# A change to a kernel

A Trainium2 kernel in Tile for eight cores. Each change is traced through the code before it is run; then its result is given, and at the end why.

## The inputs

From the reference program:

~~~python
kernel_name = 'mk_decoder_postln_d1_seqx_r4_5d1401'
~~~

The reference program's inputs, by name, type and shape, before any split over the cores:

~~~text
x: bfloat16 [32, 112, 256]
ctx_1024: bfloat16 [32, 375, 256]
L0_attn_Wq: bfloat16 [256, 256]
L0_attn_bq: bfloat16 [256]
L0_attn_Wk: bfloat16 [256, 256]
L0_attn_bk: bfloat16 [256]
L0_attn_Wv: bfloat16 [256, 256]
L0_attn_bv: bfloat16 [256]
L0_attn_Wo: bfloat16 [256, 256]
L0_attn_bo: bfloat16 [256]
L0_xattn_in_proj_weight: bfloat16 [768, 256]
L0_xattn_in_proj_bias: bfloat16 [768]
L0_xattn_out_proj_weight: bfloat16 [256, 256]
L0_xattn_out_proj_bias: bfloat16 [256]
L0_xattn_lambda_q1: bfloat16 [8]
L0_xattn_lambda_k1: bfloat16 [8]
L0_xattn_lambda_q2: bfloat16 [8]
L0_xattn_lambda_k2: bfloat16 [8]
L0_ffn_gate_w: bfloat16 [8, 256]
L0_ffn_w1: bfloat16 [8, 1024, 256]
L0_ffn_w2: bfloat16 [8, 256, 1024]
L0_ffn_w3: bfloat16 [8, 1024, 256]
~~~

## The kernel

This version passes the check below.

~~~python
import numpy as np
import concourse.bass as bass
import concourse.tile as tile
from concourse import mybir
from concourse.dve_ops import TENSOR_MUL_SAT
from concourse.libnrt import PhysicalAddress, get_dma_mask_from_physical, logical_to_physical_core_id
BF = mybir.dt.bfloat16
F32 = mybir.dt.float32
ALU = mybir.AluOpType
ACT = mybir.ActivationFunctionType
AX = mybir.AxisListType
NB, T, D, S = 4, 112, 256, 375
NT = NB * T
NS = NB * S
E, F = 8, 1024
EPS = 1e-5
N_ARMS = 128
def input_shard_spec():
    m = ("core_a", "core_b", "hbm")
    return {"x": (m, None, None), "ctx_1024": (m, None, None)}
def _const_table():
    t = np.zeros((128, 4 + 2 + 128 + 128), np.float32)
    r = np.arange(128)
    for j in range(4):
        t[:, j] = (r % 32) // 8 == j
    for j in range(2):
        t[:, 4 + j] = (r % 32) // 16 == j
    t[:, 6:134] = np.eye(128)
    t[:, 134:] = np.triu(np.ones((128, 128)), 1)
    return t
def kernel(tc, ins, outs):
    nc = tc.nc
    table = nc.inline_tensor(_const_table())
    with tc.sbuf_pool(name="top", bufs=1) as top:
        flag = top.tile([1, 1], mybir.dt.int32, name="flag")
        decoder(tc, ins, outs, table, flag)
        again = nc.values_load(flag[0:1, 0:1], min_val=0, max_val=1)
        with tc.If(again > 0):
            decoder(tc, ins, outs, table, None)
def decoder(tc, ins, outs, table, flag):
    nc = tc.nc
    safe = flag is None
    x, ctx = ins["x"], ins["ctx_1024"]
    out = outs[0]
    V, A, G, PE = nc.vector, nc.scalar, nc.gpsimd, nc.tensor
    with (
        tc.sbuf_pool(name="per", bufs=1) as sp,
        tc.sbuf_pool(name="wk", bufs=2) as wk,
    ):
        at_cm = tc.sbuf_pool(name="at", bufs=1)
        at = at_cm.__enter__()
        def load_t(dst, src):
            if not safe:
                nc.sync.dma_start_transpose(out=dst, in_=src)
                return
            rows, cols = src.shape
            with tc.psum_pool(name="ld", bufs=2) as lp:
                for lo in range(0, rows, 128):
                    m = min(128, rows - lo)
                    nat = wk.tile([128, 1024], BF, name="nat", bufs=1)
                    nc.sync.dma_start(out=nat[:m, 0:cols], in_=src[lo:lo + m, :])
                    for k in range(cols // 128):
                        pt = lp.tile([128, 128], BF, name="pt")
                        PE.transpose(pt[:, :m], nat[:m, k * 128:(k + 1) * 128], ident[:m, :m])
                        V.tensor_copy(dst[:, k, lo:lo + m], pt[:, :m])
        def tload(name, src, cols):
            t = at.tile([128, 2, cols], BF, name=name)
            load_t(t[:], src)
            return t
        ident = sp.tile([128, 128], BF, name="ident")
        if safe:
            nc.gpsimd.dma_start(out=ident[:], in_=table[:, 6:134])
        xflat = x[:, :, :].flatten_outer_dims()
        cflat = ctx[:, :, :].flatten_outer_dims()
        xT = tload("xT", xflat, NT)
        WqT = tload("WqT", ins["L0_attn_Wq"][:, :], 256)
        WkT = tload("WkT", ins["L0_attn_Wk"][:, :], 256)
        WvT = tload("WvT", ins["L0_attn_Wv"][:, :], 256)
        ipT = tload("ipT", ins["L0_xattn_in_proj_weight"][:, :], 768)
        ctxT = at.tile([128, 2, 1504], BF, name="ctxT")
        load_t(ctxT[:, :, 0:1488], cflat[0:1488, :])
        WoT = tload("WoT", ins["L0_attn_Wo"][:, :], 256)
        ctail = tload("ctail", cflat[1484:1500, :], 16)
        opT = tload("opT", ins["L0_xattn_out_proj_weight"][:, :], 256)
        def expert(pool, e):
            ts = [pool.tile([128, *sh], BF, name=f"{n}T{e}") for n, sh in (("w1", (2, F)), ("w3", (2, F)), ("w2", (8, D)))]
            for t, n in zip(ts, ("w1", "w3", "w2")):
                load_t(t[:], ins["L0_ffn_" + n][e, :, :])
            return ts
        wT = [expert(sp, e) for e in range(E - 1)]
        bcol = sp.tile([128, 4, 2], BF, name="bcol")
        ipb = ins["L0_xattn_in_proj_bias"]
        nc.scalar.dma_start(out=bcol[:, 0], in_=ins["L0_attn_bq"][:].rearrange("(g p) -> p g", p=128))
        nc.scalar.dma_start(out=bcol[:, 1], in_=ins["L0_attn_bk"][:].rearrange("(g p) -> p g", p=128))
        xn = at.tile([T, NB, D], BF, name="xn")
        nc.scalar.dma_start(out=xn[:], in_=x[:, :, :].rearrange("b t d -> t b d"))
        nc.scalar.dma_start(out=bcol[:, 2:4], in_=ipb[0:512].rearrange("(j g p) -> p j g", p=128, j=2))
        brow = sp.tile([128, 4, D], BF, name="brow")
        cmask = sp.tile([128, 6], F32, name="cmask")
        nc.gpsimd.dma_start(out=cmask[:], in_=table[:, 0:6])
        nc.gpsimd.dma_start(out=brow[:, 0], in_=ins["L0_attn_bv"][:].partition_broadcast(128))
        nc.gpsimd.dma_start(out=brow[:, 2], in_=ins["L0_attn_bo"][:].partition_broadcast(128))
        if not safe:
            nc.gpsimd.dma_start(out=ident[:], in_=table[:, 6:134])
        nc.gpsimd.dma_start(out=brow[:, 1], in_=ipb[512:768].partition_broadcast(128))
        nc.gpsimd.dma_start(out=brow[:, 3], in_=ins["L0_xattn_out_proj_bias"][:].partition_broadcast(128))
        def fill(ap, v, eng=G):
            eng.memset(ap, v)
        bcf = sp.tile([128, 4, 2], F32, name="bcf")
        V.tensor_copy(bcf[:, 0:2], bcol[:, 0:2])
        V.tensor_copy(bcf[:, 2:4], bcol[:, 2:4])
        bkm = sp.tile([128, 2], F32, name="bkm")
        V.tensor_scalar(out=bkm[:], in0=cmask[:, 4:6], scalar1=bcf[:, 1, 1:2], scalar2=None, op0=ALU.mult)
        Vs = at.tile([T, NB, 16, 17], BF, name="Vs")
        Vc = at.tile([128, NB * 3, 16, 17], BF, name="Vc")
        NE = 6
        ebuf = [at.tile([128, 2 * 448 + 16], BF, name=f"eb{i}") for i in range(NE + 4)]
        qT = at.tile([128, 2, NT + 16], BF, name="qT")
        Kbd = [at.tile([128, 2, NT], BF, name=f"Kbd{g}") for g in range(2)]
        KcT = at.tile([128, 2, 1504], BF, name="KcT")
        Qbd = at.tile([128, 2, 4, NT], BF, name="Qbd")
        xres = at.tile([T, NB, D], BF, name="xres")
        x1b = at.tile([T, NB, D], BF, name="x1b")
        x1r = at.tile([T, NB, D], BF, name="x1r")
        x1T = at.tile([128, 2, NT], BF, name="x1T")
        x2b = sp.tile([128, NB, D], BF, name="x2b")
        sid = sp.tile([128, NB, E], F32, name="sid")
        x2T = sp.tile([128, 2, NT], BF, name="x2T")
        gT = sp.tile([128, 2, E], BF, name="gT")
        rall = sp.tile([T, NB, 48], F32, name="rall")
        mhalf = sp.tile([T, 1], F32, name="mhalf")
        fill(mhalf[:], -0.5)
        one = sp.tile([T, 1], F32, name="one")
        fill(one[:], 1.0)
        eps = sp.tile([T, 1], F32, name="eps")
        fill(eps[:], EPS)
        fill(qT[:, :, NT:], 0.0)
        for i in range(NE + 4):
            fill(ebuf[i][:, 896:], 0.0)
        fill(Vs[:, :, :, 16:17], 1.0)
        fill(Vc[:, :, :, 16:17], 1.0)
        fill(KcT[:, :, 1500:], 0.0)
        fill(ctxT[:, :, 1500:], 0.0)
        fill(x2b[96:], 0.0)
        fill(sid[96:], 0.0)
        ones = sp.tile([T, 128], BF, name="ones")
        fill(ones[:], 1.0)
        iota = sp.tile([128, 2 * NT], mybir.dt.float16, name="iota")
        G.iota(iota[:], pattern=[[1, 2 * NT]], base=1, channel_multiplier=0, allow_small_or_imprecise_dtypes=True)
        for b in range(NB):
            G.tensor_tensor(out=xres[:, b], in0=xn[:, b], in1=brow[:T, 2], op=ALU.add)
        ectr = [0]
        def next_e():
            t = ebuf[ectr[0] % NE]
            ectr[0] += 1
            return t
        def ln_stats(r):
            st = wk.tile([T, 6], F32, name="st", bufs=4)
            mv = wk.tile([T, 2], F32, name="mv", bufs=4)
            rs = wk.tile([T, 1], F32, name="rs", bufs=4)
            V.bn_stats(out=st[:], in_=r)
            V.bn_aggr(out=mv[:], in_=st[:])
            V.tensor_scalar(out=mv[:, 1:2], in0=mv[:, 1:2], scalar1=EPS, scalar2=None, op0=ALU.add)
            G.tensor_tensor(out=rs[:], in0=mv[:, 1:2], in1=mhalf[:], op=ALU.pow)
            return mv, rs
        def ln(r, ob):
            ln_apply(r, ob, *ln_stats(r))
        def ln_apply(r, ob, mv, rs):
            V.tensor_scalar(out=ob, in0=r, scalar1=mv[:, 0:1], scalar2=rs[:, 0:1], op0=ALU.subtract, op1=ALU.mult)
        with tc.psum_pool(name="ps", bufs=1) as pp:
            edge = [0]
            def ms(shape, dt=F32):
                if edge[0]:
                    return wide(shape, dt)
                return pp.tile(shape, dt, name="x", bufs=2)
            def wide(shape, dt=F32):
                return pp.tile(shape, dt, name="sc", bufs=3)
            def sc():
                return pp.tile([128, 2, 512], F32, name="sc", bufs=3)
            def transpose_tokens(src, dst, al=None):
                pt = (al or ms)([128, 2, T], BF)
                for k in range(2):
                    PE.transpose(pt[:, k, :], src[:, k * 128:(k + 1) * 128], ident[:T, :T])
                V.tensor_copy(dst, pt[:])
            def warm(n):
                p = sc()
                for _ in range(n):
                    PE.matmul(p[:, 0, 0:448], wz[:, 0:128], wz[:], start=True, stop=True)
            wz = at.tile([128, 448], BF, name="wz")
            V.memset(wz[:], 0.0)
            warm(8)
            pq = sc()
            for g in range(2):
                for k in range(2):
                    PE.matmul(pq[:, g, 0:NT], WqT[:, k, g * 128:(g + 1) * 128], xT[:, k, :], start=k == 0, stop=k == 1)
            for g in range(2):
                A.activation(qT[:, g, 0:NT], pq[:, g, 0:NT], ACT.Identity, bias=bcf[:, 0, g:g + 1])
            pk = [ms([128, NT]) for _ in range(2)]
            for g in range(2):
                for k in range(2):
                    PE.matmul(pk[g][:], WkT[:, k, g * 128:(g + 1) * 128], xT[:, k, :], start=k == 0, stop=k == 1)
            V.scalar_tensor_tensor(
                out=Kbd[0][:], in0=pk[0][:].unsqueeze(1).broadcast_to([128, 2, NT]), scalar=bcf[:, 1, 0:1],
                in1=cmask[:, 4:6].unsqueeze(2).broadcast_to([128, 2, NT]), op0=ALU.add, op1=ALU.mult,
            )
            for i in range(2):
                A.activation(Kbd[1][:, i], pk[1][:], ACT.Identity, bias=bkm[:, i:i + 1], scale=cmask[:, 4 + i:5 + i])
            warm(6)
            def self_scores(b):
                es = []
                for g in range(2):
                    for h2 in range(2):
                        if (g * 2 + h2) % 2 == 0:
                            e = ebuf[(b * 2 if b < 2 else NE + (b - 2) * 2) + g]
                        p = sc()
                        for q in range(2):
                            rows = slice(64 * h2 + 32 * q, 64 * h2 + 32 * q + 32)
                            PE.matmul(p[:, q, 0:224], qT[rows, g, b * T:b * T + 128], Kbd[g][rows, :, b * T:(b + 1) * T], start=True, stop=True)
                        A.activation(e[:T, h2 * 448:(h2 + 1) * 448].rearrange("p (q n) -> p q n", q=2), p[:T, :, 0:224], ACT.Exp, scale=1.0 / 16)
                    es.append(e)
                return es
            def out_proj(o, w, res, al=None, held=False):
                al = al or ms
                oT = wk.tile([128, 2, T], BF, name="oT", bufs=4)
                transpose_tokens(o, oT[:], al)
                yield 1
                p = al([T, D])
                for k in range(2):
                    PE.matmul(p[:], oT[:, k, :], w[:, k, :], start=k == 0, stop=k == 1 and not held)
                if held:
                    PE.matmul(p[:], ident[:T, :T], res, start=False, stop=True)
                    return p
                r = wk.tile([T, D], F32, name="r", bufs=4)
                V.tensor_tensor(out=r[:], in0=p[:], in1=res, op=ALU.add)
                return r
            def self_av(b, es):
                o = at.tile([T, D], BF, name=f"os{b}")
                av = pp.tile([128, 16, 17], F32, name="x", bufs=2)
                first = True
                for g in range(2):
                    for blk in range(4):
                        for j in range(2):
                            h = g * 8 + blk * 2 + j
                            off = blk * 224 + j * 112
                            PE.matmul(av[:, h], es[g][:T, off:off + 128], Vs[:, b, h, :], start=first, stop=True, skip_group_check=True)
                            first = False
                V.reciprocal(rall[:, b, 32:48], av[:T, :, 16])
                V.tensor_tensor(
                    out=o[:].rearrange("p (h d) -> p h d", d=16), in0=av[:T, :, 0:16],
                    in1=rall[:, b, 32:48].unsqueeze(2).broadcast_to([T, 16, 16]), op=ALU.mult,
                )
                return o
            def self_out(b, o, al=None):
                r = yield from out_proj(o[:], WoT, xres[:, b], al)
                mv, rs = ln_stats(r[:])
                yield -3
                ln_apply(r[:], x1b[:, b], mv, rs)
                yield 1
                transpose_tokens(x1b[:, b], x1T[:, :, b * T:(b + 1) * T], al)
                G.tensor_tensor(out=x1r[:, b], in0=x1b[:, b], in1=brow[:T, 3], op=ALU.add)
                yield 1
                p = (al or ms)([128, 2, T])
                for g in range(2):
                    for k in range(2):
                        PE.matmul(p[:, g], ipT[:, k, g * 128:(g + 1) * 128], x1T[:, k, b * T:(b + 1) * T], start=k == 0, stop=k == 1)
                for g in range(2):
                    V.scalar_tensor_tensor(
                        out=Qbd[:, g, :, b * T:(b + 1) * T],
                        in0=p[:, g].unsqueeze(1).broadcast_to([128, 4, T]), scalar=bcf[:, 2, g:g + 1],
                        in1=cmask[:, 0:4].unsqueeze(2).broadcast_to([128, 4, T]), op0=ALU.add, op1=ALU.mult,
                    )
                yield 1
            def self_v(b2):
                p = sc()
                for i in range(2):
                    b = b2 * 2 + i
                    for k in range(2):
                        PE.matmul(p[:T, i, 0:D], xT[:, k, b * T:(b + 1) * T], WvT[:, k, :], start=k == 0, stop=k == 1)
                for i in range(2):
                    V.tensor_tensor(
                        out=Vs[:, b2 * 2 + i, :, 0:16], in0=p[:T, i, 0:D].rearrange("p (h d) -> p h d", d=16),
                        in1=brow[:T, 0].rearrange("p (h d) -> p h d", d=16), op=ALU.add,
                    )
            def ctx_keys(j):
                p = sc()
                for g in range(2):
                    for k in range(2):
                        PE.matmul(p[:, g, 0:500], ipT[:, k, 256 + g * 128:256 + (g + 1) * 128], ctxT[:, k, j * 500:(j + 1) * 500], start=k == 0, stop=k == 1)
                for g in range(2):
                    A.activation(KcT[:, g, j * 500:(j + 1) * 500], p[:, g, 0:500], ACT.Identity, bias=bcf[:, 3, g:g + 1])
            def ctx_values(u):
                p = sc()
                for i in range(2):
                    for k in range(2):
                        PE.matmul(p[:, i, 0:D], ctxT[:, k, (u + i) * 125:(u + i) * 125 + 128], ipT[:, k, 512:768], start=k == 0, stop=k == 1)
                V.tensor_tensor(
                    out=Vc[:, u:u + 2, :, 0:16], in0=p[:, :, 0:D].rearrange("p i (h d) -> p i h d", d=16),
                    in1=brow[:, 1].rearrange("p (h d) -> p h d", d=16).unsqueeze(1).broadcast_to([128, 2, 16, 16]), op=ALU.add,
                )
            def run(gen):
                for _ in gen:
                    pass
            def soft_rows(p, n, scale, blocks):
                m = wk.tile([T, 1], F32, name="rs", bufs=4)
                V.tensor_reduce(out=m[:], in_=p, axis=AX.X, op=ALU.max)
                V.tensor_scalar(out=m[:], in0=m[:], scalar1=-scale, scalar2=None, op0=ALU.mult)
                e = ebuf[0]
                A.activation(e[:T, 0:n], p, ACT.Exp, bias=m[:], scale=scale)
                c = n // blocks
                pt = wide([128, 3, 128], BF)
                for i in range(blocks):
                    PE.transpose(pt[:c, i, 0:T], e[:T, i * c:(i + 1) * c], ident[:T, :T])
                et = ebuf[1][:, 0:384].rearrange("p (i t) -> p i t", i=3)
                V.tensor_copy(et[:c, 0:blocks, 0:T], pt[:c, 0:blocks, 0:T])
                return et
            def safe_self(b):
                o = at.tile([T, D], BF, name=f"os{b}")
                for h in range(16):
                    g, blk, j = h // 8, h % 8 // 2, h % 2
                    rows = slice(32 * blk, 32 * blk + 32)
                    p = wide([T, T])
                    PE.matmul(p[:], Kbd[g][rows, j, b * T:(b + 1) * T], qT[rows, g, b * T:(b + 1) * T], start=True, stop=True)
                    et = soft_rows(p[:], T, 1.0 / 16, 1)
                    av = ms([T, 17])
                    PE.matmul(av[:], et[:T, 0, 0:T], Vs[:, b, h, :], start=True, stop=True)
                    r = rall[:, b, 32 + h:33 + h]
                    V.reciprocal(r, av[:, 16:17])
                    V.tensor_scalar(out=o[:, h * 16:(h + 1) * 16], in0=av[:, 0:16], scalar1=r, scalar2=None, op0=ALU.mult)
                return o
            def safe_cross(b):
                o = ob[b] = wk.tile([T, D], BF, name="o")
                for h in range(16):
                    g, blk = h // 8, h % 8 // 2
                    rows = slice(32 * blk, 32 * blk + 32)
                    part = wk.tile([T, 16], F32, name="part")
                    for i in range(2):
                        p = wide([T, S])
                        PE.matmul(p[:], Qbd[rows, g, h % 2 * 2 + i, b * T:(b + 1) * T], KcT[rows, g, b * S:(b + 1) * S], start=True, stop=True)
                        et = soft_rows(p[:], S, 8.0 ** -0.5, 3)
                        av = ms([T, 17])
                        for c in range(3):
                            PE.matmul(av[:], et[:125, c, 0:T], Vc[:125, b * 3 + c, h, :], start=c == 0, stop=c == 2)
                        r = rall[:, b, h * 2 + i:h * 2 + i + 1]
                        V.reciprocal(r, av[:, 16:17])
                        V.tensor_tensor(out=r, in0=r, in1=cf[:T, i:i + 1], op=ALU.mult)
                        if i == 0:
                            V.tensor_scalar(out=part[:], in0=av[:, 0:16], scalar1=r, scalar2=None, op0=ALU.mult)
                        else:
                            V.scalar_tensor_tensor(out=o[:, h * 16:(h + 1) * 16], in0=av[:, 0:16], scalar=r, in1=part[:], op0=ALU.mult, op1=ALU.add)
            if safe:
                V.tensor_copy(ctxT[:, :, 1488:1500], ctail[:, :, 4:16])
                for i in range(2):
                    self_v(i)
                for i in range(3):
                    ctx_keys(i)
                for i in range(0, 12, 2):
                    ctx_values(i)
                for b in range(NB):
                    run(self_out(b, safe_self(b)))
            else:
                es = [self_scores(0)]
                self_v(0)
                es += [self_scores(1)]
                os_ = [self_av(0, es[0])]
                run(self_out(0, os_[0]))
                es += [self_scores(2), self_scores(3)]
                os_ += [self_av(1, es[1])]
                ctx_keys(0)
                ctx_values(0)
                ctx_values(2)
                self_v(1)
                os_ += [self_av(b, es[b]) for b in (2, 3)]
                ctx_keys(1)
                V.tensor_copy(ctxT[:, :, 1488:1500], ctail[:, :, 4:16])
                ctx_keys(2)
                for u in range(4, 12, 2):
                    ctx_values(u)
            gn = sp.tile([E, D], BF, name="gn")
            nc.gpsimd.dma_start(out=gn[:], in_=ins["L0_ffn_gate_w"][:, :])
            lamv = sp.tile([128, 4, 8], BF, name="lamv")
            for i, n in enumerate(("q1", "k1", "q2", "k2")):
                nc.gpsimd.dma_start(out=lamv[:, i], in_=ins["L0_xattn_lambda_" + n][:].partition_broadcast(128))
            tri = sp.tile([128, 128], BF, name="tri")
            nc.gpsimd.dma_start(out=tri[:], in_=table[:, 134:])
            lp = sp.tile([128, 2, 8], F32, name="lp")
            ls = sp.tile([128, 2], F32, name="ls")
            cf = sp.tile([128, 2], F32, name="cf")
            lv = lamv[:].rearrange("p (a b) c -> p a b c", b=2)
            V.tensor_tensor(out=lp[:], in0=lv[:, :, 0], in1=lv[:, :, 1], op=ALU.mult)
            V.tensor_reduce(out=ls[:], in_=lp[:], axis=AX.X, op=ALU.add)
            A.activation(ls[:], ls[:], ACT.Exp)
            G.memset(cf[:, 0:1], 0.8)
            V.scalar_tensor_tensor(out=cf[:, 1:2], in0=ls[:, 1:2], scalar=-0.2, in1=ls[:, 0:1], op0=ALU.add, op1=ALU.subtract)
            V.tensor_scalar(out=cf[:, 1:2], in0=cf[:, 1:2], scalar1=0.8, scalar2=None, op0=ALU.mult)
            pg = ms([128, 2, E], BF)
            for k in range(2):
                PE.transpose(pg[:, k, :], gn[:, k * 128:(k + 1) * 128], ident[:E, :E])
            V.tensor_copy(gT[:], pg[:])
            M = sp.tile([T, NB, E], BF, name="M")
            R = route_tiles(sp)
            Pe = sp.tile([128, E, 2, NT], BF, name="P")
            Pl = {0: wk.tile([128, 2, NT], BF, name="Pl")}
            def P(e, b):
                return Pe[:, e, b] if b < 2 else Pl[e][:, b - 2]
            dummy = sp.tile([T, 1], F32, name="dummy")
            io8 = sp.tile([T, 2, E], mybir.dt.uint32, name="io8")
            G.iota(io8[:], pattern=[[0, 2], [1, E]], base=0, channel_multiplier=0)
            def scores(b, g, c, h2):
                p = sc()
                for q in range(2):
                    blk = h2 * 2 + q
                    rows = slice(32 * blk, 32 * blk + 32)
                    PE.matmul(p[:, q, 0:448], KcT[rows, g, b * S + c * 125:b * S + c * 125 + 128], Qbd[rows, g, :, b * T:(b + 1) * T], start=True, stop=True)
                return p
            def exps(p):
                e = next_e()
                A.activation(e[:125, 0:896].rearrange("p (q n) -> p q n", q=2), p[:125, :, 0:448], ACT.Exp, scale=8.0 ** -0.5)
                return e
            avs, ob = {}, {}
            def values(e, b, g, c, h2):
                if c == 0 and h2 == 0:
                    avs[b, g] = pp.tile([128, 16, 17], F32, name="x", bufs=2)
                av = avs[b, g]
                for q in range(2):
                    for j in range(4):
                        h = (h2 * 2 + q) * 2 + j // 2
                        off = q * 448 + j * 112
                        PE.matmul(av[:, h * 2 + j % 2], e[:125, off:off + 128], Vc[:125, b * 3 + c, g * 8 + h, :], start=c == 0 and h2 == 0 and q == 0 and j == 0, stop=c == 2, skip_group_check=True)
                if c == 2 and h2 == 1:
                    norm(b, g, av)
            def norm(b, g, av):
                if g == 0:
                    ob[b] = wk.tile([T, D], BF, name="o")
                rr = rall[:, b, g * 16:(g + 1) * 16]
                rc = wk.tile([T, 8, 2], F32, name="rc")
                t = wk.tile([T, 16, 17], F32, name="t")
                V.tensor_copy(t[:], av[:T])
                V.reciprocal(rr, t[:, :, 16])
                V.tensor_tensor(out=rc[:], in0=rr.rearrange("p (h s) -> p h s", s=2), in1=cf[:T].unsqueeze(1).broadcast_to([T, 8, 2]), op=ALU.mult)
                t0 = t[:, :, 0:16]
                V.tensor_tensor(out=t0, in0=t0, in1=rc[:].rearrange("p h s -> p (h s)").unsqueeze(2).broadcast_to([T, 16, 16]), op=ALU.mult)
                t2 = t0.rearrange("p (h s) d -> p h s d", s=2)
                V.tensor_tensor(out=ob[b][:, g * 128:(g + 1) * 128].rearrange("p (h d) -> p h d", d=16), in0=t2[:, :, 1], in1=t2[:, :, 0], op=ALU.add)
            def cross_out(b, al=None):
                al = al or ms
                last = b == NB - 1
                yield 0 if last else 3
                r = yield from out_proj(ob[b][:], opT, x1r[:, b], al, last)
                mv, rs = ln_stats(r[:])
                yield -3
                ln_apply(r[:], x2b[:T, b], mv, rs)
                yield 1
                transpose_tokens(x2b[:T, b], x2T[:, :, b * T:(b + 1) * T], al)
                yield 1
                gs = al([T, E])
                for k in range(2):
                    PE.matmul(gs[:], x2T[:, k, b * T:(b + 1) * T], gT[:, k, :], start=k == 0, stop=k == 1)
                route_top(nc, R, b, gs, io8, M[:, b])
                yield 2
                rk = al([T, E])
                PE.matmul(rk[:], tri[:T, :T], M[:, b], start=True, stop=b == 0)
                for bb in range(b):
                    PE.matmul(rk[:], ones[:, :T], M[:, bb], start=False, stop=bb == b - 1)
                if last:
                    counts(al)
                V.scalar_tensor_tensor(out=sid[:T, b], in0=rk[:], scalar=1.0, in1=M[:, b], op0=ALU.add, op1=ALU.mult)
                yield 0
                if last:
                    V.tensor_scalar(out=cnt[:], in0=cp[0][:], scalar1=1.0, scalar2=float(NT), op0=ALU.max, op1=ALU.min)
                    for bb in (2, 3):
                        select(V, 0, bb)
                    V.tensor_copy(pf[0][:, 1:], cp[0][:])
                V.tensor_scalar(out=R["rk"][:, b], in0=rk[:], scalar1=1.0, scalar2=None, op0=ALU.add)
                if b < 2:
                    for e in range(E):
                        if e % 2 == 0:
                            yield -1
                        select(V, e, b)
            def select(eng, e, b):
                eng.tensor_scalar(out=P(e, b), in0=iota[:, 0:NT], scalar1=sid[:, b, e:e + 1], scalar2=None, op0=ALU.is_equal)
            cnt = sp.tile([128, E], mybir.dt.int32, name="cnt")
            pf = [sp.tile([128, E + 1], F32, name=f"pf{i}") for i in range(4)]
            for t in pf:
                G.memset(t[:, 0:1], 0.0)
            cp = []
            def counts(al):
                cp.append(al([128, E]))
                for b in range(NB):
                    PE.matmul(cp[0][:], ones[:], M[:, b], start=b == 0, stop=b == NB - 1)
            if safe:
                for b in range(NB):
                    safe_cross(b)
                    run(cross_out(b))
            else:
                units = [(b, g, c, h2) for b in range(NB) for g in range(2) for c in range(3) for h2 in range(2)]
                n = len(units)
                chains = []
                eng = mybir.EngineType
                with tc.manual_schedule(engines={eng.PE, eng.Activation, eng.DVE, eng.Pool}):
                    es_, done = [], 0
                    now = [0]
                    def tick():
                        now[0] += 1
                        busy = False
                        for ch in list(chains):
                            if ch[1] <= now[0] and (ch[2] or not busy):
                                busy = busy or not ch[2]
                                lag = next(ch[0], None)
                                if lag is None:
                                    chains.remove(ch)
                                else:
                                    ch[1:] = [now[0] + abs(lag), lag < 0]
                    def start(gen):
                        chains.append([gen, now[0], False])
                    def av_upto(last):
                        nonlocal done
                        while done <= last and done < n:
                            u = units[done]
                            values(es_[done], *u)
                            done += 1
                            if done % 12 == 0 and done < n:
                                start(cross_out(u[0]))
                    start(self_out(1, os_[1]))
                    start(self_out(2, os_[2]))
                    start(self_out(3, os_[3]))
                    for p in range(0, n, 2):
                        ps = [scores(*units[p]), scores(*units[p + 1])]
                        tick()
                        edge[0] = 0
                        es_ += [exps(q) for q in ps]
                        av_upto(p - 2)
                        edge[0] = done > 0 and done % 6 == 0
                        tick()
                    edge[0] = 0
                    A.activation(dummy[:], mhalf[:], ACT.Silu)
                    av_upto(n)
                    last = cross_out(NB - 1, wide)
                    while True:
                        more = next(last, None) is not None
                        for ch in list(chains):
                            if next(ch[0], None) is None:
                                chains.remove(ch)
                        if not more and not chains:
                            break
        at_cm.__exit__(None, None, None)
        late_cm = tc.sbuf_pool(name="late", bufs=1)
        late = late_cm.__enter__()
        mine = [late.tile([T, D], BF, name=f"mine{b}") for b in range(NB)]
        fsend = late.tile([16, 2], BF, name="fsend")
        fever = late.tile([16, 8, 2], BF, name="fever")
        wT.append(expert(late, E - 1))
        with tc.psum_pool(name="ps2", bufs=1) as pp:
            def sh(eng, i, dims):
                r = eng.shape_register(i)
                eng.move_shape([r], [dims])
                return r
            pr, ar, vr = {}, {}, {}
            def regs(e):
                for eng, d in ((V, vr), (PE, pr), (A, ar)):
                    d[e] = sh(eng, e, [(1, eng.value_load(cnt[0:1, e:e + 1]))])
            yc = late.tile([128, 2, 3 * NT], BF, name="yc")
            yt = [late.tile([128, 2, 512], BF, name=f"yt{i}") for i in range(2)]
            PwT = late.tile([128, 7, NT + 16], BF, name="PwT")
            every = [late.tile([T, 8, D], BF, name=f"every{b}") for b in range(NB)]
            Pw = late.tile([T, NB, 2, 2 * NT], BF, name="Pw")
            ysm = late.tile([128, 7, D], BF, name="ysm")
            off = sp.tile([128, E + 1], mybir.dt.int32, name="off")
            slot = sp.tile([T, NB, 2], F32, name="slot")
            cs = sp.tile([T, NB, E], F32, name="cs")
            z8 = sp.tile([T, NB, 2, E], F32, name="z8")
            xs = {}
            def dispatch(e, k):
                if k == 0:
                    xs[e] = late.tile([128, 2, 512], BF, name="xs", bufs=2)
                xg = pp.tile([128, 512], F32, name="xg", bufs=1)
                for b in range(NB):
                    PE.matmul(xg[:, 0:NT].shape_from_register(pr[e]), x2b[:, b, k * 128:(k + 1) * 128], P(e, b).shape_from_register(pr[e]), start=b == 0, stop=b == NB - 1)
                if k == 0 or e > 0:
                    A.activation(xs[e][:, k, 0:NT].shape_from_register(ar[e]), xg[:, 0:NT].shape_from_register(ar[e]), ACT.Copy)
                else:
                    V.tensor_copy(xs[e][:, k, 0:NT].shape_from_register(vr[e]), xg[:, 0:NT].shape_from_register(vr[e]))
            def prefix():
                for i, d in enumerate((1, 2, 4)):
                    G.tensor_copy(pf[i + 1][:, 0:d], pf[i][:, 0:d])
                    G.tensor_tensor(out=pf[i + 1][:, d:], in0=pf[i][:, d:], in1=pf[i][:, :E + 1 - d], op=ALU.add)
                G.tensor_scalar(out=off[:], in0=pf[3][:], scalar1=2.0 * NT, scalar2=None, op0=ALU.min)
                G.tensor_tensor(out=cs[:], in0=R["rk"][:], in1=pf[3][:T, 0:E].unsqueeze(1).broadcast_to([T, NB, E]), op=ALU.add)
                G.tensor_tensor(out=z8[:], in0=R["oh"][:], in1=cs[:].unsqueeze(2).broadcast_to([T, NB, 2, E]), op=ALU.mult)
            def weights(b, i):
                V.tensor_scalar(out=Pw[:, b, i], in0=iota[:T, :], scalar1=slot[:, b, i:i + 1], scalar2=R["rz"][:, b, i:i + 1], op0=ALU.is_equal, op1=ALU.mult)
                if i == 1:
                    G.tensor_tensor(out=Pw[:, b, 0], in0=Pw[:, b, 0], in1=Pw[:, b, 1], op=ALU.add)
            def weights_t(w):
                pt = pp.tile([128, NT], BF, name="xg", bufs=1)
                for b in range(NB):
                    PE.transpose(pt[:, b * T:(b + 1) * T], Pw[:, b, 0, w * 128:(w + 1) * 128], ident[:T, :T])
                A.activation(PwT[:, w, 0:NT], pt[:], ACT.Copy)
            def second(e, f, h, y):
                for d in range(2):
                    PE.matmul(y[d][:].shape_from_register(pr[e]), wT[e][2][:, f, d * 128:(d + 1) * 128], h[:].shape_from_register(pr[e]), start=f == 0, stop=f == 7)
                if f == 7:
                    t = yt[e % 2]
                    A.activation(t[:, 0, 0:NT].shape_from_register(ar[e]), y[0][:].shape_from_register(ar[e]), ACT.Copy)
                    if e == E - 1:
                        V.tensor_copy(t[:, 1, 0:NT].shape_from_register(vr[e]), y[1][:].shape_from_register(vr[e]))
                    else:
                        A.activation(t[:, 1, 0:NT].shape_from_register(ar[e]), y[1][:].shape_from_register(ar[e]), ACT.Copy)
                    o = G.value_load(off[0:1, e:e + 1], min_val=0, max_val=2 * NT)
                    G.tensor_copy(yc[:, :, bass.ds(o, NT)], t[:, :, 0:NT])
            windows = {(4, 6): 0, (5, 0): 1, (5, 6): 2, (6, 0): 3, (6, 6): 4, (7, 0): 5, (7, 3): 6}
            eng = mybir.EngineType
            with tc.manual_schedule(engines={eng.PE, eng.Activation, eng.DVE, eng.Pool}):
                regs(0)
                dispatch(0, 0)
                dispatch(0, 1)
                prefix()
                for t in yt:
                    G.memset(t[:], 0.0)
                G.memset(PwT[:, :, NT:], 0.0)
                rw = route_weights(nc, R)
                regs(1)
                pend, step, hold = [], 0, 0
                bad = wk.tile([T, 1], BF, name="bad")
                def own_flag():
                    lo, hi = (wk.tile([T, 1], F32, name=n) for n in ("lo", "hi"))
                    flat = rall[:].rearrange("p b h -> p (b h)")
                    V.memset(fsend[:], 0.0)
                    V.tensor_reduce(out=hi[:], in_=flat, axis=AX.X, op=ALU.max)
                    V.tensor_reduce(out=lo[:], in_=flat, axis=AX.X, op=ALU.min)
                    V.tensor_scalar(out=hi[:], in0=hi[:], scalar1=1.0e25, scalar2=None, op0=ALU.is_lt)
                    V.tensor_scalar(out=lo[:], in0=lo[:], scalar1=1.0e-25, scalar2=hi[:], op0=ALU.is_gt, op1=ALU.mult)
                    V.tensor_scalar(out=bad[:], in0=lo[:], scalar1=-1.0, scalar2=1.0, op0=ALU.mult, op1=ALU.add)
                def send_flag():
                    p = pp.tile([16, 1], F32, name="xg", bufs=1)
                    PE.matmul(p[:], ones[0:T, 0:16], bad[:], start=True, stop=True)
                    V.tensor_scalar(out=fsend[:, 0:1], in0=p[:], scalar1=1.0, scalar2=None, op0=ALU.min)
                for e in range(E):
                    y = [pp.tile([128, NT], F32, name=f"y{d}", bufs=1) for d in range(2)]
                    for f in range(8):
                        step += 1
                        fs = slice(f * 128, (f + 1) * 128)
                        h1 = pp.tile([128, NT], F32, name="h1", bufs=2)
                        h3 = pp.tile([128, NT], F32, name="h3", bufs=3)
                        for hh, w in ((h1, wT[e][0]), (h3, wT[e][1])):
                            for k in range(2):
                                PE.matmul(hh[:].shape_from_register(pr[e]), w[:, k, fs], xs[e][:, k, 0:NT].shape_from_register(pr[e]), start=k == 0, stop=k == 1)
                        s = late.tile([128, NT], BF, name="s", bufs=3)
                        A.activation(s[:].shape_from_register(ar[e]), h1[:].shape_from_register(ar[e]), ACT.Silu)
                        h = late.tile([128, NT], BF, name="h", bufs=7)
                        V.custom_op(TENSOR_MUL_SAT, out=h[:].shape_from_register(vr[e]), in0=s[:].shape_from_register(vr[e]), in1=h3[:].shape_from_register(vr[e]), s0=3.3e38, s1=-3.3e38)
                        pend.append((e, f, h, y))
                        for _ in range(2):
                            if len(pend) > 3 and (pend[0][1] > 0 or step >= hold):
                                if pend[0][1] == 7:
                                    hold = step + 2
                                second(*pend.pop(0))
                        if e + 1 < E:
                            if f == 0:
                                Pl[e + 1] = wk.tile([128, 2, NT], BF, name="Pl")
                                for b in (2, 3):
                                    V.tensor_scalar(out=P(e + 1, b).shape_from_register(vr[e + 1]), in0=iota[:, 0:NT].shape_from_register(vr[e + 1]), scalar1=sid[:, b, e + 1:e + 2], scalar2=None, op0=ALU.is_equal)
                            if f in (2, 4):
                                dispatch(e + 1, f // 2 - 1)
                        if e == 0:
                            next(rw, None)
                        if f == 5 and e + 2 < E:
                            regs(e + 2)
                        if (e, f) == (0, 5):
                            V.tensor_reduce(out=slot[:], in_=z8[:], axis=AX.X, op=ALU.add)
                        if f == 6 and e < NB:
                            weights(e, 0)
                        if f == 1 and 0 < e <= NB:
                            weights(e - 1, 1)
                        if (e, f) == (5, 3):
                            own_flag()
                        if (e, f) == (7, 5):
                            send_flag()
                        if (e, f) in windows:
                            weights_t(windows[e, f])
                for q in pend:
                    second(*q)
                for i in range(5):
                    warm = pp.tile([128, NT], F32, name="xg", bufs=1)
                    PE.matmul(warm[:], ident[:], PwT[:, i, 0:NT], start=True, stop=True)
                for w in range(7):
                    pt = pp.tile([128, D], BF, name=("h1", "h3")[w % 2], bufs=2 + w % 2)
                    for d in range(2):
                        PE.transpose(pt[:, d * 128:(d + 1) * 128], yc[:, d, w * 128:(w + 1) * 128], ident[:])
                    (V.tensor_copy if w % 2 else A.copy)(ysm[:, w], pt[:])
                A.activation(dummy[:], mhalf[:], ACT.Sqrt, bias=one[:])
                ps = {}
                for b in range(NB):
                    p = ps[b] = pp.tile([128, D], F32, name=("h1", "h3")[b % 2], bufs=2 + b % 2)
                    for w in range(7):
                        PE.matmul(p[:], PwT[:, w, b * T:b * T + 128], ysm[:, w], start=w == 0, stop=False)
                    PE.matmul(p[:T], ident[:T, :T], x2b[:T, b], start=False, stop=True)
                st = [wk.tile([T, 6], F32, name=f"fs{b}") for b in range(NB)]
                mv = [wk.tile([T, 2], F32, name=f"fm{b}") for b in range(NB)]
                sd = [wk.tile([T, 1], F32, name=f"fd{b}") for b in range(NB)]
                def stats(b):
                    V.bn_stats(out=st[b][:], in_=ps[b][:T])
                    V.bn_aggr(out=mv[b][:], in_=st[b][:])
                    A.activation(sd[b][:], mv[b][:, 1:2], ACT.Sqrt, bias=eps[:])
                def final(b):
                    V.reciprocal(sd[b][:], sd[b][:])
                    ln_apply(ps[b][:T], mine[b][:, 0:D], mv[b], sd[b])
                stats(0)
                for b in range(NB):
                    if b + 1 < NB:
                        stats(b + 1)
                    final(b)
            rows = out[:, :, :].rearrange("(r b) t d -> b t r d", r=8)
            if safe:
                with tc.collective(replica_groups=[list(range(8))], shared_outs=[t[:] for t in every], sems=NB) as cc:
                    for b in range(NB):
                        cc.remote_dma_broadcast_einops(every[b][:], mine[b][:], remote_sem=cc.sems[b], repeat="R p f -> S p R f")
                    for b in range(NB):
                        cc.wait_inc(cc.sems[b], 16, acquire=[every[b][:]])
                        (nc.sync if b % 2 == 0 else nc.scalar).dma_start(out=rows[b], in_=every[b][:])
            else:
                with tc.collective(replica_groups=[list(range(8))], shared_outs=[fever[:], *(t[:] for t in every)], sems=NB + 1) as cc:
                    cc.remote_dma_broadcast_einops(fever[:], fsend[:], remote_sem=cc.sems[NB], repeat="R p f -> S p R f")
                    cc.wait_inc(cc.sems[NB], 16, acquire=[fever[:]])
                    for arm in tc.SwitchCoreId([eng.Pool, eng.SP, eng.Activation], n=N_ARMS):
                        chip = arm.logical - arm.logical % 8
                        phys = [logical_to_physical_core_id(chip + r, arm.node_id_4) for r in range(8)]
                        masks = [get_dma_mask_from_physical(q, phys[0]) for q in phys]
                        to = PhysicalAddress.from_phys(phys[0])
                        me = arm.logical % 8
                        for b in range(NB):
                            cc.remote_dma(every[b][:, me], mine[b][:], remote_sem=cc.sems[b], pid=to.pnc, routing_id=to.rid, dma_engine_mask=masks[me])
                        if me == 0:
                            for b in range(NB):
                                cc.wait_inc(cc.sems[b], sum(m.bit_count() for m in masks), acquire=[every[b][:]])
                                (nc.sync if b % 2 == 0 else nc.scalar).dma_start(out=rows[b], in_=every[b][:])
                p = pp.tile([1, 8], F32, name="xg", bufs=1)
                PE.matmul(p[:], ones[0:16, 0:1], fever[:, :, 0], start=True, stop=True)
                bad = wk.tile([1, 1], F32, name="bads")
                V.tensor_reduce(out=bad[:], in_=p[:], axis=AX.X, op=ALU.add)
                V.tensor_scalar(out=flag[:], in0=bad[:], scalar1=1.0, scalar2=None, op0=ALU.min)
        late_cm.__exit__(None, None, None)
def route_tiles(sp):
    t = lambda n, *sh: sp.tile([T, NB, *sh], F32, name=f"r{n}")
    r = dict(s=t("s", E), ng=t("ng", E), m=t("m", 8), oh=t("oh", 2, E), fac=t("fac", 2, E), d=t("d", 2, E),
             keep=t("keep", 2, E), ex=t("ex", 2, E), z=t("z", 2), rz=t("rz", 2), rk=t("rk", E))
    r["ix"] = sp.tile([T, NB, 8], mybir.dt.uint32, name="rix")
    return r
def route_top(nc, r, b, gs, io8, M):
    V = nc.vector
    oh = r["oh"][:, b]
    V.max(out=r["m"][:, b], in_=gs[:])
    V.max_index(out=r["ix"][:, b], in_max=r["m"][:, b], in_values=gs[:])
    V.tensor_tensor(out=oh, in0=io8[:], in1=r["ix"][:, b, 0:2].unsqueeze(2).broadcast_to([T, 2, E]), op=ALU.is_equal)
    V.tensor_tensor(out=M, in0=oh[:, 0], in1=oh[:, 1], op=ALU.add)
    V.tensor_copy(r["s"][:, b], gs[:])
def route_weights(nc, r):
    V, A = nc.vector, nc.scalar
    s, d, fac, keep, ex, oh = r["s"], r["d"], r["fac"], r["keep"], r["ex"], r["oh"]
    mb = r["m"][:, :, 0:2].unsqueeze(3).broadcast_to([T, NB, 2, E])
    V.scalar_tensor_tensor(out=r["ng"][:], in0=s[:], scalar=-1.0, in1=s[:], op0=ALU.mult, op1=ALU.max)
    V.tensor_tensor(out=d[:], in0=mb, in1=s[:].unsqueeze(2).broadcast_to([T, NB, 2, E]), op=ALU.subtract)
    V.tensor_tensor(out=fac[:], in0=mb, in1=r["ng"][:].unsqueeze(2).broadcast_to([T, NB, 2, E]), op=ALU.max)
    yield
    V.scalar_tensor_tensor(out=keep[:], in0=fac[:], scalar=0.02, in1=d[:], op0=ALU.mult, op1=ALU.is_ge)
    V.tensor_scalar(out=d[:], in0=d[:], scalar1=0.0, scalar2=None, op0=ALU.max)
    V.tensor_tensor(out=keep[:, :, 1], in0=keep[:, :, 1], in1=oh[:, :, 0], op=ALU.subtract)
    yield
    A.activation(ex[:], d[:], ACT.Tanh, scale=0.5)
    yield
    V.tensor_scalar(out=d[:], in0=ex[:], scalar1=1.0, scalar2=None, op0=ALU.add)
    V.tensor_scalar(out=ex[:], in0=ex[:], scalar1=-1.0, scalar2=1.0, op0=ALU.mult, op1=ALU.add)
    V.reciprocal(d[:], d[:])
    V.tensor_tensor(out=ex[:], in0=ex[:], in1=keep[:], op=ALU.mult)
    yield
    V.tensor_tensor(out=ex[:], in0=ex[:], in1=d[:], op=ALU.mult)
    V.tensor_reduce(out=r["z"][:], in_=ex[:], axis=AX.X, op=ALU.add)
    yield
    V.reciprocal(r["rz"][:], r["z"][:])
~~~

## The check

Each version is built for the chip and then run in the instruction-level simulator with its race detector on. The run must end, and the outputs must be finite and agree with the reference within bounds. A version can fail by a data race, a semaphore race, a deadlock, NaN or inf, wrong values, a read of memory that it has not written, or a refusal by the build. The simulator fills memory that was never written with NaN and refuses most reads of bytes that still belong to an earlier tile. Tile gives a tile its slot at its first write; tiles of one tag take their slots in the order in which the code first writes them, while other ready work may be reordered; a deadlock over slots is found when the kernel is built.

## Change 1, to the kernel above

~~~diff
--- before.py
+++ after.py
@@ -554,7 +554,7 @@
                 r = eng.shape_register(i)
                 eng.move_shape([r], [dims])
                 return r
-            pr, ar, vr = {}, {}, {}
+            pr, ar, vr, last = {}, {}, {}, []
             def regs(e):
                 for eng, d in ((V, vr), (PE, pr), (A, ar)):
                     d[e] = sh(eng, e, [(1, eng.value_load(cnt[0:1, e:e + 1]))])
@@ -599,12 +599,13 @@
                 for d in range(2):
                     PE.matmul(y[d][:].shape_from_register(pr[e]), wT[e][2][:, f, d * 128:(d + 1) * 128], h[:].shape_from_register(pr[e]), start=f == 0, stop=f == 7)
                 if f == 7:
+                    if e == E - 1:
+                        A.activation(yc[:, 0, bass.ds(last[0], NT)], y[0][:], ACT.Copy)
+                        V.tensor_copy(yc[:, 1, bass.ds(last[1], NT)], y[1][:])
+                        return
                     t = yt[e % 2]
-                    A.activation(t[:, 0, 0:NT].shape_from_register(ar[e]), y[0][:].shape_from_register(ar[e]), ACT.Copy)
-                    if e == E - 1:
-                        V.tensor_copy(t[:, 1, 0:NT].shape_from_register(vr[e]), y[1][:].shape_from_register(vr[e]))
-                    else:
-                        A.activation(t[:, 1, 0:NT].shape_from_register(ar[e]), y[1][:].shape_from_register(ar[e]), ACT.Copy)
+                    for d in range(2):
+                        A.activation(t[:, d, 0:NT].shape_from_register(ar[e]), y[d][:].shape_from_register(ar[e]), ACT.Copy)
                     o = G.value_load(off[0:1, e:e + 1], min_val=0, max_val=2 * NT)
                     G.tensor_copy(yc[:, :, bass.ds(o, NT)], t[:, :, 0:NT])
             windows = {(4, 6): 0, (5, 0): 1, (5, 6): 2, (6, 0): 3, (6, 6): 4, (7, 0): 5, (7, 3): 6}
@@ -663,6 +664,8 @@
                                 dispatch(e + 1, f // 2 - 1)
                         if e == 0:
                             next(rw, None)
+                        if (e, f) == (7, 4):
+                            last += [q.value_load(off[0:1, e:e + 1], min_val=0, max_val=2 * NT) for q in (A, V)]
                         if f == 5 and e + 2 < E:
                             regs(e + 2)
                         if (e, f) == (0, 5):
@@ -687,10 +690,9 @@
                     for d in range(2):
                         PE.transpose(pt[:, d * 128:(d + 1) * 128], yc[:, d, w * 128:(w + 1) * 128], ident[:])
                     (V.tensor_copy if w % 2 else A.copy)(ysm[:, w], pt[:])
-                A.activation(dummy[:], mhalf[:], ACT.Sqrt, bias=one[:])
                 ps = {}
                 for b in range(NB):
-                    p = ps[b] = pp.tile([128, D], F32, name=("h1", "h3")[b % 2], bufs=2 + b % 2)
+                    p = ps[b] = pp.tile([128, D], F32, name=("y0", "y1", "h1", "h3")[b], bufs=(1, 1, 2, 3)[b])
                     for w in range(7):
                         PE.matmul(p[:], PwT[:, w, b * T:b * T + 128], ysm[:, w], start=w == 0, stop=False)
                     PE.matmul(p[:T], ident[:T, :T], x2b[:T, b], start=False, stop=True)
@@ -700,14 +702,11 @@
                 def stats(b):
                     V.bn_stats(out=st[b][:], in_=ps[b][:T])
                     V.bn_aggr(out=mv[b][:], in_=st[b][:])
-                    A.activation(sd[b][:], mv[b][:, 1:2], ACT.Sqrt, bias=eps[:])
                 def final(b):
-                    V.reciprocal(sd[b][:], sd[b][:])
+                    V.tensor_scalar(out=sd[b][:], in0=mv[b][:, 1:2], scalar1=EPS, scalar2=-0.5, op0=ALU.add, op1=ALU.pow)
                     ln_apply(ps[b][:T], mine[b][:, 0:D], mv[b], sd[b])
-                stats(0)
                 for b in range(NB):
-                    if b + 1 < NB:
-                        stats(b + 1)
+                    stats(b)
                     final(b)
             rows = out[:, :, :].rearrange("(r b) t d -> b t r d", r=8)
             if safe:
~~~

### Trace

**Step 1. The hunks.**
1. `pr, ar, vr, last = {}, {}, {}, []`: a new list under a name used earlier in `decoder`.
2. `second`: for `e == E - 1`, `f == 7`, the path through `yt` and GpSimd is replaced by an ACT write of `yc[:, 0, ...]` and a Vector write of `yc[:, 1, ...]`. The sources are `y[0][:]` and `y[1][:]` in PSUM at full width, and the offsets come from registers. For other experts the two ACT copies are now in a loop.
3. At `(7, 4)`: two `value_load`s of `off[0:1, 7:8]`, on ACT and on Vector.
4. The warming `Sqrt` activation goes, and the final `ps[b]` tiles move to tags `y0, y1, h1, h3`.
5. `stats` loses its ACT `Sqrt`; `final` uses a Vector `tensor_scalar` with `add` then `pow`; the stagger between `stats` and `final` goes.

**Step 2. The name `last`.** Could the earlier `last = cross_out(NB - 1, wide)` leak in? That generator is consumed before the `late` pool opens, and the new assignment rebinds the name to `[]`. `cross_out` and `av_upto` have their own `last`. `second` reads the enclosing `last`, and `last += [...]` runs in `decoder` itself, so the scope is right.

When is `last[0]` first used? `second(7, 7, ...)` needs the entry appended at `(7, 7)`, which is after `(7, 4)`. The list then holds two values, in the order ACT, Vector, and each is used on its own engine. This closes.

**Step 3. The offset and its bounds.** `off` is written by `G.tensor_scalar(out=off[:], ...)` in `prefix()`, long before `(7, 4)`, and Tile orders that read. With `max_val=2 * NT` = 896 and a width of 448, the end is at most 1344, and `yc` is `[128, 2, 3 * NT]` = 1344 columns. The write stays in bounds.

**Step 4. Order of writes into `yc`.** Expert 6 writes columns off[6] to off[6]+447 through `G.tensor_copy`; expert 7 must overwrite the part from off[7]. `pend` is a queue popped from the front, so `second(6, 7)` is traced before `second(7, 7)`. The write-after-write between GpSimd and ACT or Vector is a tile dependency with register offsets. ACT takes plane 0 and Vector plane 1, so those two are disjoint. The transposes read `yc` afterwards. No race is seen here.

**Step 5. What does `y[0][:]` hold when it is read?** The writer is

`PE.matmul(y[d][:].shape_from_register(pr[e]), ..., start=f == 0, stop=f == 7)`

and `pr[e]` comes from `move_shape([r], [(1, value_load(cnt[0:1, e:e+1]))])`. So the matmul writes cnt[7] columns, not 448.

How large is cnt[7]? `counts` adds the columns of `M` over 4 × 112 = 448 tokens, and each token sets two of eight experts. The total is 896 over eight experts, a mean of 112. cnt[7] equals 448 only if every token chose expert 7.

By hand, with cnt[7] = 112: for f = 0 the matmul with `start` writes columns 0 to 111; f = 1 to 6 add to the same columns; f = 7 adds again. Columns 112 to 447 of this tile get no write from any of the eight.

The removed ACT line limited its read with `.shape_from_register(ar[e])`, and the removed Vector line with `vr[e]`. The new lines,

`A.activation(yc[:, 0, bass.ds(last[0], NT)], y[0][:], ACT.Copy)` and
`V.tensor_copy(yc[:, 1, bass.ds(last[1], NT)], y[1][:])`,

read all 448 columns.

**Step 6. Whose bytes are columns cnt[7] to 447?** `y` is made anew per expert: `pp.tile([128, NT], F32, name=f"y{d}", bufs=1)`. Expert 7's tile takes the single slot of `y0` after expert 6's. If cnt[6] = 130, columns 112 to 129 still hold expert 6's sums; beyond the largest earlier count lie bytes from the `ps` pool's tiles, or bytes never written. Does anything clear them? A `start` matmul clears written-bits over its bank, not data, as the Trainium skill states on its PSUM page, so it gives those columns no new contents. No memset touches `y`.

Could the full read be harmless because the tail is never consumed? In values, yes: off[7] + cnt[7] = 896, so the tail lands at columns 896 and above, while `yc[:, d, w * 128:(w + 1) * 128]` for w = 0 to 6 stops at 896. The read itself still happens, though, and the check refuses most reads of bytes that belong to an earlier tile, whatever becomes of the result. The other path covered exactly this with `G.memset(t[:], 0.0)` on `yt` before its full-width `t[:, :, 0:NT]` read; `y` has no such cover. This is a failure whenever cnt[7] is below 448.

**Step 7. The final PSUM tags.** `ps[0]` and `ps[1]` take `y0` and `y1` with one buffer each, and `h1`, `h3` keep 2 and 3. With `xg` that is eight banks, unchanged. The `y0` slot is released after the ACT read, which precedes the transposes feeding the new matmul, so no slot cycle arises. A `[128, 256]` fp32 tile is 1 KiB and fits its bank.

**Step 8. The `pow` on Vector.** Operands: `mv[b][:, 1:2]` in SBUF, two immediates, output `sd[b]` fp32, already allocated. `mv` is written by `bn_aggr` before it, and Tile orders that. Is `pow` legal on Vector? The other use of it is `G.tensor_tensor(..., op=ALU.pow)` on GpSimd, and the Trainium skill does not say whether Vector's ALU has it. This stays open as a second risk, which the build would meet first. The math, (var + EPS)^-0.5, matches the removed sqrt and reciprocal.

**Step 9. Removed blocks.** `dummy` is still used by the `Silu` warm-up; `one` and `eps` are merely filled and unread. Dropping the stagger changes only timing.

**Step 10. Weighing.** The full-width read of `y[0]` and `y[1]` reaches columns that expert 7's register-shaped matmuls never wrote, on every schedule, unless all tokens choose expert 7. It comes before the transposes and the output. A build refusal of `pow` on Vector is possible but unsupported by the printed lines. The forecast is a refused read of stale or unwritten PSUM in the first pass through `second(7, 7)`.

Verdict before the run: it reads memory that it has not written, or goes out of bounds (chance of passing: 12 in 100).

### Result

The version read memory that it had not written, or went out of bounds.

~~~text
concourse.bass_interp.WorkerFailure: Worker process crashed during simulation: 1 (exit code 1), 2 (exit code 1), 3 (exit code 1), 4 (exit code 1), 5 (exit code 1), 6 (exit code 1), 7 (exit code 1), 8 (exit code 1)
Worker 1 raised RuntimeError: Attempt to read data for psum tensor y0_2592 (id: 278) accessed memory that's potentially conflicting with
- sc_1311 (line 179, id: 116)
- y0_2454 (line 639, id: 256)
~~~

## Trying a fix

Steps 5 and 6 found this fault: y0_2592 is expert 7's `y[0]`, y0_2454 an earlier tile of tag `y0`, and sc_1311 a `ps` tile. A repair must give all 448 columns contents; clearing both planes keeps the direct register-offset copies.

~~~diff
--- before.py
+++ after.py
@@ -597,4 +597,7 @@
                 A.activation(PwT[:, w, 0:NT], pt[:], ACT.Copy)
             def second(e, f, h, y):
+                if (e, f) == (E - 1, 0):
+                    for d in range(2):
+                        V.memset(y[d][:], 0.0)
                 for d in range(2):
                     PE.matmul(y[d][:].shape_from_register(pr[e]), wT[e][2][:, f, d * 128:(d + 1) * 128], h[:].shape_from_register(pr[e]), start=f == 0, stop=f == 7)
~~~

The memsets write both tiles in full before expert 7's first matmul, whose `start` clears bits but not data, so the tails read zero. They follow expert 6's traced reads of the same slots, and the Vector work those reads need is already queued, so no cycle is expected. PSUM totals stay the same. Hidden risks are Vector's `pow`, the two register-offset writes and the new tags of `ps`; none looks likely to fail. Chance of passing: 80 in 100.

The patched version stopped with an error in the simulator.

~~~text
concourse.bass_interp.WorkerFailure: Worker process crashed during simulation: 1 (exit code 1), 2 (exit code 1), 3 (exit code 1), 4 (exit code 1), 5 (exit code 1), 6 (exit code 1), 7 (exit code 1), 8 (exit code 1)
Worker 1 raised NotImplementedError: DVE TensorScalarPtr wait:S[DVE_88]>=298 out=[dt.float32@fd0_2827_set:[[1, 112], [1, 1]]] in=[dt.float32@fm0_2823_set+1:[[2, 112], [1, 1]], 0.00001, -0.5] op0=AluOpType.add reverse0=False op1=AluOpType.pow reverse1=False apply_transpose=False is_tensor_scalar_addr=False is_scalar_tensor_tensor=False is_tensor_tensor_scan=False negate_second_output=False  update:S[DVE_88]++1 layer=timed_kernel: pow has no VectorE implementation on trn2 (neuron-cc rejects it); use GpSimd
(The other workers' errors are in this exception's `raised`, and on stderr.)
~~~

### A second try, on top of the first

The first fault is gone: the simulator passed the reads of `y0` and reached a later fault that it had hidden. The message names `pow` as op1 of a Vector TensorScalarPtr, with output fd0_2827 and input fm0_2823 at offset 1, so it is `final(0)`: `V.tensor_scalar(out=sd[b][:], ...)` with the immediates 1e-5 and -0.5. The change put `pow` there in place of the `Sqrt` and `reciprocal`. Vector has no implementation of it on trn2, so step 8's open point was the fault, and all four values of `b` share the line. A repair must keep the root off ACT and compute the power on GpSimd. `ln_stats` already does so: Vector adds `EPS` into `mv[:, 1:2]` and `G.tensor_tensor` raises that to `mhalf`. That printed form is known to run, which a GpSimd `tensor_scalar` with `pow` is not.

~~~diff
--- before.py
+++ after.py
@@ -707,5 +707,6 @@
                     V.bn_aggr(out=mv[b][:], in_=st[b][:])
                 def final(b):
-                    V.tensor_scalar(out=sd[b][:], in0=mv[b][:, 1:2], scalar1=EPS, scalar2=-0.5, op0=ALU.add, op1=ALU.pow)
+                    V.tensor_scalar(out=mv[b][:, 1:2], in0=mv[b][:, 1:2], scalar1=EPS, scalar2=None, op0=ALU.add)
+                    G.tensor_tensor(out=sd[b][:], in0=mv[b][:, 1:2], in1=mhalf[:], op=ALU.pow)
                     ln_apply(ps[b][:T], mine[b][:, 0:D], mv[b], sd[b])
                 for b in range(NB):
~~~

Both instructions have the form and shapes of `ln_stats`, which ran earlier in the same simulation. All their operands are in SBUF, `mhalf` is still live in `sp`, and `ln_apply` waits for `sd[b]`. No tile is added and the mean in column 0 is untouched. GpSimd waits only for earlier Vector work, so no cycle arises. The remaining risk is a fault after the final normalisation, in the sends or in the values, which the change leaves alone. Chance of passing: 92 in 100.

The patched version passed the check.

The run confirms that the memsets and the GpSimd power together satisfy the check; it was not run on a chip. The patch cures both faults: all 448 columns get contents, and no Vector `pow` remains. It gives up the power on Vector, so each `final` crosses to GpSimd and back, and it adds two full-width Vector writes before expert 7's first `second`. The memsets change no column that the transposes read, so for the wide read they satisfy the check's rule and alter no output. The first forecast's "none looks likely to fail" was wrong about `pow`. Both uses of "A repair must" were too strict. A read held to expert 7's count, as before the change, would also keep the rule on leftover bytes, and the old `Sqrt` and `reciprocal` would also avoid Vector's `pow`. The repairs chosen keep what the change set out to do.

## Why change 1 failed

The deciding rule is the check's: most reads of bytes that still belong to an earlier tile are refused, this one included, even if the result is never used. In the passing kernel the read was limited by `.shape_from_register(ar[e])` and `vr[e]`, and the full-width `t[:, :, 0:NT]` was covered by `G.memset(t[:], 0.0)`.

The runs showed a second fault. Its rule is that Vector has no `pow` on trn2, as the simulator's message states. Before the change, ACT's `Sqrt` and Vector's `reciprocal` did this work, and the one `pow`, in `ln_stats`, was on GpSimd.

On a chip (not run), the code shows no harm from the wide read: off[7] plus the count of expert 7 is 896, so the stale tail lands at column 896 or later, and the transposes stop at 896. Only the checker objects to that read. The `pow` is different: the message says that neuron-cc rejects it.

The trace in hindsight. The forecast was right. Step 5 decided it, by setting the register-shaped matmul beside the full-width read; step 6 named both kinds of leftover bytes that the message lists. Recounted: 4 × 112 = 448 tokens, 896 choices, mean 112, 896 + 448 = 1344, and 1 + 1 + 2 + 3 + 1 = 8 banks.

Step 8 left `pow` on Vector open and expected the build to meet it first. The check's build let it through, and the simulator stopped on it once the first fault was gone. Step 10 gave it too little weight.

To carry over. When a copy out of PSUM loses its register-given width, compare the width it reads with the width the matmuls write in that same tile, and look for a write that covers the rest, even where the surplus is never used later. When an operation moves to another engine, confirm that the engine has it.
